# A change to a kernel

A Trainium2 kernel in raw Bass. Each change is traced through the code before it is run; then its result is given, and at the end why.

## The inputs

The reference program's inputs, by name, type and shape:

~~~text
x: float32 [6250, 48]
src: int32 [206250]
dst: int32 [206250]
edge_attr_40: float32 [206250, 40]
edge_weight: float32 [206250]
node_type_119: int32 [6250]
node_vec: float32 [6250]
L1_gnn_W1: float32 [48, 40]
L1_gnn_b1: float32 [48]
L1_gnn_W2: float32 [48, 48]
L1_gnn_b2: float32 [48]
L1_gnn_emb: float32 [119, 32]
L1_gnn_adaptW: float32 [32, 32]
L1_gnn_gamma: float32 [48]
L1_gnn_beta: float32 [48]
~~~

## The kernel

This version passes the check below. Parts that the changes do not touch are left out, as marked.

~~~python
from contextlib import ExitStack, contextmanager
import concourse.bass as bass
from concourse import mybir
F32 = mybir.dt.float32
BF16 = mybir.dt.bfloat16
I32 = mybir.dt.int32
U16 = mybir.dt.uint16
ALU = mybir.AluOpType
ACT = mybir.ActivationFunctionType
AX = mybir.AxisListType
P = 128
NODES = 6250
EDGES = 206250
C = 48
RA = 40
EM = 32
# ... lines 17 to 19 left out
NB = -(-NODES // P)
NN = NB * P
G = 16
SLOTS = 3
NT = -(-EDGES // (P * G))
K = NT * G
RW = C + 2
RG = 16
RS = 6
ROH = RS // 2
RT = -(-(K + NB) // RG)
RT += RT % 2
RC = RT * RG
RCP = -(-RC // P)
AW = 64
HG = G // 2
TW = EM + C + 1
# ... lines 37 to 44 stand in the diff
    return ap.unsqueeze(2).broadcast_to([ap.shape[0], ap.shape[1], n])
def wait_apart(e, sem, value, passed):
    e.wait_ge(sem, value)
    e.sem_inc(passed, 1)
def first_turn(i):
    return isinstance(i, int) and i == 0
def over_tiles(e, n, slots, *steps, beside=None, after={}):
    assert all(lag <= n % slots for _, lag in steps)
    for t in range(slots + n % slots):
        for step, lag in steps:
            if t >= lag:
                step(*divmod(t - lag, slots))
        if t in after:
            after[t]()
    with e.Fori(1, n // slots) as turn:
        for k in range(slots):
            for step, lag in steps:
                ahead, s = divmod(n % slots + k - lag, slots)
                step(turn + ahead if ahead else turn, s)
        if beside:
            beside(turn)
    if n - 1 in after:
        after[n - 1]()
    for t in range(n, n + max(lag for _, lag in steps)):
        for step, lag in steps:
            if t - lag < n:
                step(*divmod(t - lag, slots))
def tiles_of(s, n, slots):
    return (n - s + slots - 1) // slots
def build(nc, x, src, dst, edge_attr, edge_weight, node_type, node_vec, W1T, b1, W2T, b2,
          emb, embT, adaptWT, gamma, beta, out):
    table0 = nc.dram_tensor("table0", (NN, EM + C), F32).ap()
# ... lines 77 to 80 left out
    perm0 = nc.dram_tensor("perm0", (RC * P, RW), F32).ap()
    perm1 = nc.dram_tensor("perm1", (RC * P, RW), F32).ap()
    bucket_of = nc.dram_tensor("bucket_of", (2, P * RCP), I32).ap()
    ctx = ExitStack()
    with ctx:
        def sb(name, shape, dt=F32, to=ctx):
            return to.enter_context(nc.sbuf_tensor(name, shape, dt))
        def ps(name, shape, dt=F32, to=ctx):
            return to.enter_context(nc.psum_tensor(name, shape, dt))
        def sem(name, to=ctx):
            return to.enter_context(nc.semaphore(name))
        passed = sem("passed")
# ... lines 93 to 100 left out
        src_i = sb("src_i", [P, K], I32)
        dst_i = sb("dst_i", [P, K], I32)
# ... lines 103 to 106 left out
        near = sb("near", [P, 1], I32)
# ... lines 108 to 112 left out
        dinv = sb("dinv", [P, NB])
        type_e = sb("type_e", [P, NB, 2 * EM])
        x1 = sb("x1", [P, NB, C])
        z_i = sb("z_i", [P, NB], I32)
        src_cnt = sb("src_cnt", [P, NB])
        far_cnt = sb("far_cnt", [P, NB])
        w1 = sb("w1", [2 * RA, 2 * C])
        w2 = sb("w2", [2 * C + 1, 2 * C])
# ... lines 121 to 131 stand in the diff
            trow = sb("trow", [NEL, 2 * EM], F32, ph)
            hi_i = sb("hi_i", [P, K], I32, ph)
            lo_i = sb("lo_i", [P, K], I32, ph)
            lo16 = sb("lo16", [P, K], BF16, ph)
            hi16 = sb("hi16", [P, K], BF16, ph)
            oh_lo = sb("oh_lo", [P, 2, P, G], BF16, ph)
            oh_hi = sb("oh_hi", [P, 2, NB, G], BF16, ph)
            tab = sb("tab", [P, NB, EM + C], F32, ph)
            expo = sb("expo", [P, NB], F32, ph)
            deg1 = sb("deg1", [P, NB], F32, ph)
            dst_f = sb("dst_f", [P, K], F32, ph)
            low, high = sb("low", [P, NT], F32, ph), sb("high", [P, NT], F32, ph)
# ... lines 144 to 151 left out
            (src_in, dst_in, wl, types_in, tready, tstored, types_got, qready, wz, io, blank, consts, keyed,
             oh_ready, oh_used, counted, degs, roots, tabbed, stored, v, across, spread_done) = (
                sem(n, ph) for n in ("src_in", "dst_in", "wl", "types_in", "tready", "tstored", "types_got",
# ... lines 155 to 157 left out
            with nc.Block() as block:
                @block.sync
                def _(e):
                    e.dma_start(src_i[:, :], src).then_inc(src_in, 16)
                    e.dma_start(dst_i[:, :], dst).then_inc(dst_in, 16)
                    e.dma_start(weight[:, :], edge_weight).then_inc(wl, 16)
                    e.dma_start(x1[:, :, :], x.rearrange("(h l) c -> l h c", l=P)).then_inc(wl, 16)
# ... lines 165 to 170 left out
                    for k in range(2):
                        e.dma_start(w1[RA * k:RA * (k + 1), C * k:C * (k + 1)], W1T).then_inc(wl, 16)
                        e.dma_start(w2[C * k:C * (k + 1), C * k:C * (k + 1)], W2T).then_inc(wl, 16)
                        e.dma_start(w2[2 * C:2 * C + 1, C * k:C * (k + 1)], b2).then_inc(wl, 16)
                    e.wait_ge(blank, 1)
# ... lines 176 to 184 stand in the diff
                    e.dma_start(embt[:, :], embT).then_inc(types_in, 16)
                    e.dma_start(adt[:, :], adaptWT).then_inc(types_in, 16)
                    e.dma_start(trow[:, 0:EM], emb).then_inc(types_in, 16)
                    e.wait_ge(qready, 1)
                    e.activation(trow[:, EM:2 * EM], qps[:, :], ACT.Copy).then_inc(tready, 1)
# ... lines 190 to 193 left out
                    e.activation(tab[:, :, 0:EM], type_e[:, :, 0:EM], ACT.Copy).then_inc(tready, 1)
                @block.tensor
                def _(e):
# ... lines 197 to 203 left out
                    def count(i, s):
                        e.wait_ge(oh_ready, 2 * (2 * i + s + 1))
# ... lines 206 to 217 left out
                    e.transpose(turned[0:NT, 0, 0:P], low[:, :], ident[:, :]).then_inc(across, 1)
                    e.transpose(turned[0:NT, 1, 0:P], high[:, :], ident[:, :]).then_inc(across, 1)
# ... lines 220 to 224 left out
                def _(e):
# ... lines 226 to 229 left out
                    e.memset(zeros[:, :], 0.0).then_inc(blank, 1)
                    e.wait_ge(types_in, 64)
                    e.wait_ge(tstored, 16)
                    for h in range(NB):
                        e.indirect_dma_start(out=type_e[:, h, :], out_offset=None, in_=type_rows,
                                             in_offset=bass.IndirectOffsetOnAxis(ap=z_i[:, h:h + 1], axis=0)
# ... lines 236 to 242 stand in the diff
                    def done(ins):
                        ins.then_inc(v, 1)
                        steps[0] += 1
                        e.wait_ge(v, steps[0])
                    e.memset(w1[:, :], 0.0).then_inc(wz, 1)
                    e.memset(w2[:, :], 0.0).then_inc(wz, 1)
                    e.memset(zero16[:, :], 0.0)
                    e.memset(expo[:, :], -0.5)
# ... lines 251 to 253 left out
                    e.tensor_copy(number[:, :, :], bc_last(iota_f[:, :], G)).then_inc(keyed, 1)
# ... lines 255 to 257 left out
                    e.tensor_scalar(hi_i[:, :], src_i[:, :], 7, None, ALU.logical_shift_right).then_inc(consts, 1)
                    e.tensor_scalar(lo_i[:, :], src_i[:, :], P - 1, None, ALU.bitwise_and).then_inc(consts, 1)
# ... lines 260 to 263 left out
                    def onehots(i, s):
                        t = 2 * i + s
                        e.wait_ge(oh_used, t + 1)
                        e.tensor_tensor(oh_lo[:, s], number[:, :, :], bc_mid(lo16[:, bass.ds(t * G, G)], P),
                                        ALU.is_equal).then_inc(oh_ready, 1)
                        e.tensor_tensor(oh_hi[:, s], number[:, 0:NB, :],
                                        bc_mid(hi16[:, bass.ds(t * G, G)], NB),
                                        ALU.is_equal).then_inc(oh_ready, 1)
                    over_tiles(e, NT, 2, (onehots, 0))
                    by_tile = dst_f[:, :].rearrange("p (t g) -> p t g", g=G)
                    e.wait_ge(dst_in, 16)
                    done(e.tensor_copy(dst_f[:, :], dst_i[:, :]))
                    e.wait_ge(counted, 1)
# ... lines 277 to 288 stand in the diff
                    e.wait_ge(across, 2)
                    done(e.tensor_reduce(ends2[0:NT, 0:1], turned[0:NT, 0, 0:P], AX.X, ALU.min))
                    done(e.tensor_reduce(ends2[0:NT, 1:2], turned[0:NT, 1, 0:P], AX.X, ALU.max))
                    done(e.tensor_tensor(ends2[0:NT, 1:2], ends2[0:NT, 1:2], ends2[0:NT, 0:1], ALU.subtract))
                    for k in range(2):
                        done(e.tensor_scalar(diag[0:NT, k, :], ident[0:NT, 0:NT], ends2[0:NT, k:k + 1], None,
                                             ALU.mult))
                    e.wait_ge(spread_done, 2)
                    done(e.tensor_copy(win_f[:, :], spread_w[:, 0, 0:NT]))
                    done(e.tensor_copy(win_i[:, :], win_f[:, :]))
                    done(e.tensor_reduce(worst[:, :], spread_w[:, 1, 0:NT], AX.X, ALU.max))
                    done(e.tensor_scalar(near[:, :], worst[:, :], float(P), None, ALU.is_lt))
                    done(e.tensor_tensor(d_off[:, :].rearrange("p (t g) -> p t g", g=G), by_tile,
                                         bc_last(win_f[:, :], G), ALU.subtract))
        @contextmanager
        def only(e, general):
            if not general:
                yield
                return
            flag = e.value_load(near[0:1, 0:1], min_val=0, max_val=1)
# ... lines 309 to 316 stand in the diff
                self.cid = sb("cid" + tag, [P, RCP], F32, ph)
                self.cmp = sb("cmp" + tag, [P, RCP, NB], F32, ph)
# ... lines 319 to 326 stand in the diff
            def tensor(self, e):
# ... lines 328 to 338 stand in the diff
                steps = [0]
                def done(ins):
                    ins.then_inc(self.v, 1)
                    steps[0] += 1
                    e.wait_ge(self.v, steps[0])
                done(e.memset(start[:, NB:SW], 0.0))
                e.wait_ge(self.summed, 2)
                done(e.tensor_scalar(tot_i[:, :], pref[:, 1, 0:NB], float(P - 1), None, ALU.add))
                done(e.tensor_scalar(tot_i[:, :], tot_i[:, :], 7, None, ALU.logical_shift_right))
                done(e.tensor_copy(chunks[:, :], tot_i[:, :]))
                done(e.tensor_tensor_scan(ends[:, :], chunks[:, :], chunks[:, :], 0.0, ALU.add,
                                          ALU.bypass))
                done(e.tensor_tensor(start[:, 0:NB], ends[:, :], chunks[:, :], ALU.subtract))
                done(e.tensor_scalar(start[:, 0:NB], start[:, 0:NB], float(P), -1.0, ALU.mult,
                                     ALU.add))
                e.wait_ge(self.cid_in, 1)
                done(e.tensor_tensor(cmp[:, :, :], bc_last(cid[:, :], NB), bc_mid(ends[:, :], RCP), ALU.is_ge))
                done(e.tensor_reduce(bof[:, :], cmp[:, :, :], AX.X, ALU.add))
# ... lines 357 to 362 stand in the diff
            done(e.tensor_tensor_scan(run[:, :], mask[:, :], mask[:, :], start[:, bass.ds(h, 1)], ALU.add,
                                      ALU.bypass))
            done(e.copy_predicated(pos[:, :], mask[:, :], run[:, :]))
        def rows_of_places(e, pos, a, b, done):
            done(e.tensor_copy(a[:, :], pos[:, :]))
            done(e.tensor_scalar(b[:, :], a[:, :], P - 1, 4, ALU.bitwise_and, ALU.logical_shift_left))
            done(e.tensor_scalar(pos_i[:, :], a[:, :], 7, RG - 1, ALU.logical_shift_right, ALU.bitwise_and))
# ... lines 370 to 376 stand in the diff
                mask = sb("mask" + tag, [P, K], U16, ph)
# ... lines 378 to 384 stand in the diff
                        steps = [0]
                        def done(ins):
                            ins.then_inc(v, 1)
                            steps[0] += 1
                            e.wait_ge(v, steps[0])
                        with only(e, True):
                            done(e.tensor_scalar(key_i[:, :], node[:, :], 7, None, ALU.logical_shift_right))
                            done(e.tensor_copy(key[:, :], key_i[:, :]))
                            for h in range(NB):
                                done(e.tensor_scalar(run[:, :], key[:, :], float(h), 0.0, ALU.is_equal,
                                                     ALU.add, accum_out=far_cnt[:, h:h + 1]))
# ... lines 396 to 398 left out
                            with e.Fori(0, NB) as h:
                                own = [0]
                                def in_turn(ins):
                                    ins.then_inc(turn, 1)
                                    own[0] += 1
                                    e.wait_ge(turn, 3 * h + own[0])
                                    e.sem_inc(passed, 1)
                                place_bucket(e, h, (key, mask, run, pos), in_turn)
                            rows_of_places(e, pos, key_i, run[:, :].bitcast(I32), done)
# ... lines 408 to 410 left out
                    @block.tensor
                    def _(e):
                        with only(e, True):
                            e.wait_ge(counts, 1)
                            starts.tensor(e)
# ... lines 416 to 422 stand in the diff
                rows = sb("rows" + tag, [P, RS, RG, RW], F32, ph)
                part = sb("part" + tag, [P, RS, 3, RG, RW], BF16, ph)
                onehot = sb("onehot" + tag, [P, ROH, P, RG], BF16, ph)
                low16 = sb("low16" + tag, [P, RS, RG], BF16, ph)
                btab = sb("btab" + tag, [1, P * RCP], I32, ph)
                rows_in = [sem(f"rows_in{s}" + tag, ph) for s in range(RS)]
                keyed, bt_in, oh_ready, used, high, rested, mid, lowp, summed = (
                    sem(n + tag, ph) for n in ("keyed_r", "bt_in", "oh_ready2", "used", "high", "rested", "mid", "lowp",
                                               "summed2"))
                rows_d = perm.rearrange("(t p g) c -> t p (g c)", p=P, g=RG)
# ... lines 433 to 435 left out
                with nc.Block() as block:
                    @block.sync
                    def _(e):
# ... lines 439 to 443 left out
                        with only(e, general):
                            e.dma_start(btab[:, :], bucket_of[which:which + 1, :]).then_inc(bt_in, 16)
                            over_tiles(e, RT, RS, (load, 0))
                            e.wait_ge(summed, 1)
                    @block.scalar
                    def _(e):
                        def high_part(i, s):
# ... lines 451 to 453 left out
                            e.activation(part[:, s, 0], rows[:, s], ACT.Copy).then_inc(high, 1)
# ... lines 455 to 460 left out
                    def _(e):
                        def take(i, s):
                            e.wait_ge(high, RS * i + s + 1)
# ... lines 464 to 468 left out
                    def _(e):
                        def onehots(i, s):
# ... lines 471 to 473 left out
                            e.tensor_tensor(onehot[:, s % ROH], number[:, :, :], bc_mid(low16[:, s, :], P),
                                            ALU.is_equal).then_inc(oh_ready, 1)
# ... lines 476 to 479 left out
                        with only(e, general):
                            over_tiles(e, RT, RS, (onehots, 1), (low_part, 2))
                            e.wait_ge(summed, 1)
# ... lines 483 to 486 left out
                    def _(e):
                        regs = [e.alloc_register(f"bucket{g}" + tag) for g in range(2 * RG)]
                        flat = acc[:, :, :].rearrange("p b c -> p (b c)")
                        at = []
                        def tile(i, s):
# ... lines 492 to 494 left out
                            e.wait_ge(oh_ready, RS * i + s + 1)
                            e.wait_ge(lowp, RS * i + s + 1)
                            for g in range(RG):
                                for k in range(3):
                                    mm = e.matmul(flat[:, bass.ds(at[s % 2 * RG + g], RW)], onehot[:, s % ROH, :, g],
# ... lines 500 to 502 left out
                        with only(e, general):
                            for b in range(7):
                                e.matmul(acc[:, b, :], zero16[:, 0:P], zero16[:, :], start=True, stop=False,
                                         skip_group_check=True)
                            e.wait_ge(bt_in, 16)
                            over_tiles(e, RT, RS, (tile, 0))
                            for b in range(7):
# ... lines 510 to 522 stand in the diff
            e.tensor_tensor(val, val, bc_last(mean, C), ALU.subtract).then_inc(centred, 1)
        def variance(e, done, squares, var, ask):
            done(e.tensor_reduce(var, squares, AX.X, ALU.add))
# ... lines 526 to 532 stand in the diff
            sidx = sb("sidx0", [P, SLOTS, G], I32, ph)
            ecomp = sb("ecomp0", [P, SLOTS, G * EM], F32, ph)
            onehot = sb("onehot0", [P, SLOTS, G, P], F32, ph)
            key = sb("key_s", [P, K], F32, ph)
            key_i = sb("key_is", [P, K], I32, ph)
            mask = sb("mask_s", [P, K], U16, ph)
            run = sb("run_s", [P, K], F32, ph)
            pos = sb("pos_s", [P, K], F32, ph)
            sums = ps("sums0", [P, SLOTS, 512], F32, ph)
# ... lines 542 to 551 stand in the diff
                    steps = [0]
                    def done(ins):
                        ins.then_inc(v, 1)
                        steps[0] += 1
                        e.wait_ge(v, steps[0])
                    def indices(i, s, far):
                        cols = bass.ds((SLOTS * i + s) * G, G)
                        if not first_turn(i):
                            e.wait_ge((scattered if far else gathered)[s], 16 * G * i)
                        e.tensor_copy(gidx[:, s, :], src_i[:, cols]).then_inc(idx_ready, 1)
                        if far:
                            e.tensor_copy(sidx[:, s, :], pos_i[:, cols]).then_inc(idx_ready, 1)
                            e.tensor_copy(slot[:, s, :, EM + C], dst_lo[:, cols]).then_inc(idx_ready, 1)
                    def near_onehot(i, s):
                        if not first_turn(i):
                            e.wait_ge(summed, SLOTS * (i - 1) + s + 1)
                        e.tensor_tensor(onehot[:, s], bc_mid(iota_f[:, :], G),
                                        bc_last(d_off[:, bass.ds((SLOTS * i + s) * G, G)], P),
                                        ALU.is_equal).then_inc(oh_ready, 1)
                    def add_window(i, s):
                        t = SLOTS * i + s
                        first = e.value_load(win_i[0:1, bass.ds(t, 1)], min_val=0, max_val=NN - 1)
                        e.wait_ge(summed, t + 1)
                        if not first_turn(i) or t > 0:
                            e.wait_ge(added, t)
                        at = accT[:, bass.ds(first, P)]
                        e.tensor_tensor(at, at, sums[0:C, s, 0:P], ALU.add).then_inc(added, 1)
                    def cutoff():
                        rounded, turns, whole = pos, run, key_i
                        e.tensor_scalar(turns[:, :], weight[:, :], 1.0 / (2 * CUTOFF), None,
                                        ALU.mult).then_inc(conv, 1)
                        e.wait_ge(conv, 1)
                        e.tensor_copy(whole[:, :], turns[:, :]).then_inc(conv, 1)
                        e.wait_ge(conv, 2)
                        e.tensor_copy(rounded[:, :], whole[:, :]).then_inc(conv, 1)
                        e.wait_ge(conv, 3)
                        e.tensor_tensor(turns[:, :], turns[:, :], rounded[:, :], ALU.subtract).then_inc(conv, 1)
                        e.wait_ge(sq, 1)
                        e.tensor_tensor(turns[:, :], turns[:, :], turns[:, :], ALU.mult).then_inc(sq, 1)
                        e.wait_ge(sq, 2)
                        e.tensor_scalar(turns[:, :], turns[:, :], -1.0, 1.0, ALU.mult, ALU.add).then_inc(sq, 1)
                        e.wait_ge(sq, 3)
                        e.scalar_tensor_tensor(weight[:, :], weight[:, :], CUTOFF, turns[:, :], ALU.is_lt,
                                               ALU.mult).then_inc(sq, 1)
                        e.wait_ge(sq, 4)
                    e.memset(slot[:, :, :, EM + C:EM + RW], 0.0).then_inc(lo_ready, 1)
                    e.wait_ge(lo_ready, 1)
                    is_near = e.value_load(near[0:1, 0:1], min_val=0, max_val=1)
# ... lines 600 to 605 left out
                    with e.If(is_near == 1):
# ... lines 607 to 614 left out
                        def place(turn):
                            own = [0]
                            def in_turn(ins):
                                ins.then_inc(turn_done, 1)
                                own[0] += 1
                                e.wait_ge(turn_done, 3 * PB * (turn - 1) + own[0])
# ... lines 621 to 628 left out
                def _(e):
                    def tile(i, s):
                        t = SLOTS * i + s
                        e.wait_ge(gathered[s], 16 * G * (i + 1))
                        e.wait_ge(oh_ready, t + 1)
                        if not first_turn(i):
                            e.wait_ge(added, SLOTS * (i - 1) + s + 1)
# ... lines 636 to 638 left out
                        mm.then_inc(summed, 1)
                    is_near = e.value_load(near[0:1, 0:1], min_val=0, max_val=1)
                    with e.If(is_near == 1):
                        starts.tensor(e)
                        over_tiles(e, NT, SLOTS, (tile, 0))
                @block.scalar
                def _(e):
                    e.wait_ge(conv, 4)
                    e.activation(run[:, :], run[:, :], ACT.Sin, scale=3.1415925).then_inc(sq, 1)
                    def compact_rows(i, s):
                        e.wait_ge(gathered[s], 16 * G * (i + 1))
                        if not first_turn(i):
                            e.wait_ge(estored[s], 16 * i)
                        e.activation(ecomp[:, s, :].rearrange("p (g c) -> p g c", c=EM),
                                     slot[:, s, :, 0:EM], ACT.Copy).then_inc(compact, 1)
# ... lines 654 to 672 stand in the diff
                def _(e):
                    def gather(i, s, far):
                        t = SLOTS * i + s
                        if not first_turn(i):
                            e.wait_ge(compact, t - SLOTS + 1)
                            if not far:
                                e.wait_ge(summed, t - SLOTS + 1)
                        wait_apart(e, idx_ready, (3 if far else 1) * (t + 1), passed)
                        for g in range(G):
                            e.indirect_dma_start(out=slot[:, s, g, 0:EM + C], out_offset=None, in_=table0,
# ... lines 683 to 685 left out
                    def scatter(i, s):
                        wait_apart(e, gathered[s], 16 * G * (i + 1), passed)
                        for g in range(G):
                            e.indirect_dma_start(out=perm0,
                                                 out_offset=bass.IndirectOffsetOnAxis(ap=sidx[:, s, g:g + 1],
                                                                                      axis=0),
                                                 in_=slot[:, s, g, EM:EM + RW], in_offset=None
                                                 ).then_inc(scattered[s], 16)
                    starts.pool(e)
                    e.wait_ge(lo_ready, 1)
                    is_near = e.value_load(near[0:1, 0:1], min_val=0, max_val=1)
                    with e.If(is_near == 1):
                        over_tiles(e, NT, SLOTS, (lambda i, s: gather(i, s, False), 0))
# ... lines 699 to 705 stand in the diff
        agg = sb("agg0", [P, NB, RW], F32, agg_ctx)
        reduce_rows(0, perm0, agg, "a", True)
        with ExitStack() as ph:
            tmp = sb("tmp0", [P, NB, C], F32, ph)
            tab = sb("tab1", [P, NB, TW], F32, ph)
# ... lines 711 to 713 left out
            expo = sb("expo0", [P, NB], F32, ph)
            back = ps("back", [P, 2, 512], F32, ph)
            (turned, taken, v, centred, squared, ask, answer, typed, tabbed, highs, rested, mids, lows, padded,
             stored) = (
                sem(n, ph) for n in ("turned_t", "taken_t", "v0", "centred0", "squared0", "ask0", "answer0",
                                     "typed0", "tabbed0", "highs0", "rested0", "mids0", "lows0", "padded0",
                                     "stored0"))
            with nc.Block() as block:
                @block.tensor
                def _(e):
                    is_near = e.value_load(near[0:1, 0:1], min_val=0, max_val=1)
# ... lines 725 to 734 left out
                def _(e):
                    steps = [0]
                    def done(ins):
                        ins.then_inc(v, 1)
                        steps[0] += 1
                        e.wait_ge(v, steps[0])
                    is_near = e.value_load(near[0:1, 0:1], min_val=0, max_val=1)
# ... lines 742 to 759 left out
                    def second_table(k, a, b):
# ... lines 761 to 763 left out
                        e.tensor_tensor(tab[:, a:b, EM:EM + C], xs, bc_last(nv[:, a:b], C),
                                        ALU.mult).then_inc(tabbed, 1)
# ... lines 766 to 775 left out
                def _(e):
                    e.activation(tab[:, :, 0:EM], type_e[:, :, EM:2 * EM], ACT.Copy).then_inc(typed, 1)
                    e.activation(tab[:, :, EM + C], nv[:, :], ACT.Copy).then_inc(typed, 1)
                    e.wait_ge(typed, 2)
                    def square(k, a, b):
                        e.wait_ge(centred, k + 1)
                        e.activation(tmp[:, a:b, :], x1[:, a:b, :], ACT.Square).then_inc(squared, 1)
                    def high_part(k, a, b):
                        e.wait_ge(tabbed, k + 1)
                        e.activation(prt[:, a:b, 0:TW], tab[:, a:b, :], ACT.Copy).then_inc(highs, 1)
# ... lines 786 to 790 left out
                def _(e):
                    e.memset(prt[:, :, 3 * TW:PW], 0.0).then_inc(padded, 1)
                    for k, (a, b) in enumerate(PARTS):
                        e.wait_ge(ask, k + 1)
                        e.tensor_tensor(mean[:, a:b], var[:, a:b], expo[:, a:b], ALU.pow).then_inc(answer, 1)
                @block.sync
                def _(e):
                    e.wait_ge(padded, 1)
                    for k, (a, b) in enumerate(PARTS):
                        e.wait_ge(lows, k + 1)
                        e.dma_start(parts1[P * a:P * b, :].rearrange("(h l) c -> l h c", l=P),
                                    prt[:, a:b, :]).then_inc(stored, 16)
                    with only(e, True):
                        e.dma_start(table1.rearrange("(h l) c -> l h c", l=P), tab[:, :, :]
                                    ).then_inc(stored, 16)
# ... lines 806 to 812 stand in the diff
            win = sb("win", [P, SLOTS, PW], BF16, ph)
            got = sb("got", [P, SLOTS, G, TW], F32, ph)
            msg = sb("msg", [P, SLOTS, G, RW], F32, ph)
            gidx = sb("gidx1", [P, SLOTS, G], I32, ph)
            sidx = sb("sidx1", [P, SLOTS, G], I32, ph)
# ... lines 818 to 821 left out
            prod = sb("prod", [P, G, EM], F32, ph)
# ... lines 823 to 829 left out
            gathered = [sem(f"gathered{s}b", ph) for s in range(SLOTS)]
            scattered = [sem(f"scattered{s}b", ph) for s in range(SLOTS)]
            ea_in = [sem(f"ea_in{s}", ph) for s in range(SLOTS)]
            (idx_ready, ones_ready, turned, turned_sb, hidden, hidden_sb, gated, gate_used, msg_ready, own,
             oh_ready, oh_turned, oh_sb, picked, picked_sb) = (
                sem(n + "b", ph) for n in ("idx_ready", "ones_ready", "turned", "turned_sb", "hidden",
# ... lines 836 to 847 left out
            with nc.Block() as block:
                @block.sync
                def _(e):
                    def program(is_near):
                        def load(i, s):
                            t = SLOTS * i + s
                            if is_near:
                                first = e.value_load(win_i[0:1, bass.ds(t, 1)], min_val=0, max_val=NN - 1)
# ... lines 856 to 861 left out
                            if is_near:
                                e.dma_start(win[:, s, :], parts1[bass.ds(first, P), :]).then_inc(ea_in[s], 16)
# ... lines 864 to 866 left out
                def _(e):
                    e.wait_ge(ones_ready, 1)
                    def program(is_near):
# ... lines 870 to 912 left out
                        def tile(i, s):
                            e.wait_ge(ea_in[s], (48 if is_near else 32) * (i + 1))
                            if is_near:
                                e.wait_ge(oh_ready, SLOTS * i + s + 1)
# ... lines 917 to 976 left out
                def _(e):
                    e.memset(hid[2 * C:2 * C + 1, :, :], 1.0).then_inc(ones_ready, 1)
                    def program(is_near):
                        def indices(i, s):
# ... lines 981 to 984 left out
                            e.tensor_copy(sidx[:, s, :], pos_i[:, cols]).then_inc(idx_ready, 1)
                            if not is_near:
                                e.tensor_copy(gidx[:, s, :], dst_i[:, cols]).then_inc(idx_ready, 1)
                        def onehots(i, s):
# ... lines 989 to 991 left out
                            e.tensor_tensor(onehot[:, s], number[:, :, :],
                                            bc_mid(d_off[:, bass.ds(t * G, G)], P),
                                            ALU.is_equal).then_inc(oh_ready, 1)
                        def messages(i, s):
                            t = SLOTS * i + s
                            cols = bass.ds(t * G, G)
                            e.wait_ge(ea_in[s], (48 if is_near else 32) * (i + 1))
# ... lines 999 to 1003 left out
                            e.tensor_tensor(prod[:, :, :], es[:, s, :].rearrange("p (g c) -> p g c", c=EM),
                                            got[:, s, :, 0:EM], ALU.mult).then_inc(own, 1)
                            e.wait_ge(own, own0 + 1)
                            e.tensor_reduce(logit[:, :], prod[:, :, :], AX.X, ALU.add).then_inc(own, 1)
                            e.wait_ge(own, own0 + 2)
                            for hf in range(2):
                                gs = slice(hf * HG, (hf + 1) * HG)
                                e.wait_ge(gated, 2 * t + hf + 1)
                                e.tensor_tensor(val[:, hf], gate[:, hf, 0:HG * C].rearrange(
                                    "p (g c) -> p g c", c=C), bc_last(logit[:, gs], C),
                                    ALU.add).then_inc(gate_used, 1)
                            e.wait_ge(gate_used, 2 * t + 2)
                            for hf in range(2):
                                gs = slice(hf * HG, (hf + 1) * HG)
                                e.tensor_tensor(val[:, hf], val[:, hf], got[:, s, gs, EM:EM + C],
                                                ALU.mult).then_inc(own, 1)
# ... lines 1020 to 1022 left out
                            for hf in range(2):
                                gs = slice(hf * HG, (hf + 1) * HG)
                                e.tensor_tensor(msg[:, s, gs, 0:C], val[:, hf],
                                                bc_last(weight[:, bass.ds(t * G + hf * HG, HG)], C),
                                                ALU.mult).then_inc(msg_ready, 1)
                            e.tensor_copy(msg[:, s, :, C], src_lo[:, cols]).then_inc(msg_ready, 1)
                            e.tensor_copy(msg[:, s, :, C + 1], got[:, s, :, EM + C]).then_inc(msg_ready, 1)
                            e.wait_ge(msg_ready, 4 * t + 2)
                        if is_near:
                            over_tiles(e, NT, SLOTS, (onehots, 0), (indices, 1), (messages, 1))
                        else:
                            over_tiles(e, NT, SLOTS, (indices, 0), (messages, 1))
# ... lines 1035 to 1041 stand in the diff
                            for g in range(G):
                                e.indirect_dma_start(out=got[:, s, g, :], out_offset=None, in_=table1,
                                                     in_offset=bass.IndirectOffsetOnAxis(
                                                         ap=gidx[:, s, g:g + 1], axis=0)
                                                     ).then_inc(gathered[s], 16)
                        def scatter(i, s):
                            t = SLOTS * i + s
                            e.wait_ge(idx_ready, (1 if is_near else 2) * (t + 1))
# ... lines 1050 to 1060 left out
                        for s in range(SLOTS):
                            e.wait_ge(scattered[s], 16 * G * tiles_of(s, NT, SLOTS))
                    both_ways(e, program)
        with ExitStack() as ph:
# ... lines 1065 to 1070 left out
            expo = sb("expo1", [P, NB], F32, ph)
            v, shifted, ready, stored = (sem(n, ph) for n in ("v1", "shifted1", "ready1", "stored1"))
            centred, squared, ask, answer = ([sem(n + k, ph) for k in ("x", "y")] for n in (
                "centred1", "squared1", "ask1", "answer1"))
            with nc.Block() as block:
                @block.vector
                def _(e):
                    steps = [0]
                    def done(ins):
                        ins.then_inc(v, 1)
                        steps[0] += 1
                        e.wait_ge(v, steps[0])
# ... lines 1083 to 1103 left out
                    def scale(k, a, b):
                        ys = y[:, a:b, :]
                        e.wait_ge(answer[1], k + 1)
                        e.tensor_tensor(ys, ys, bc_last(mean[:, a:b], C), ALU.mult).then_inc(ready, 1)
# ... lines 1108 to 1117 left out
                def _(e):
                    e.tensor_tensor(x_bet[:, :, :], x1[:, :, :], bc_mid(bet[:, :], NB), ALU.add
                                    ).then_inc(shifted, 1)
                    def inverse_root(norm):
                        def step(k, a, b):
                            e.wait_ge(ask[norm], k + 1)
                            e.tensor_tensor(mean[:, a:b], var[:, a:b], expo[:, a:b],
                                            ALU.pow).then_inc(answer[norm], 1)
# ... lines 1126 to 1128 left out
                def _(e):
                    full = NODES // P
                    for k, (a, b) in enumerate(PARTS):
                        e.wait_ge(ready, k + 1)
                        b = min(b, full)
                        e.dma_start(out[a * P:b * P, :].rearrange("(h l) c -> l h c", l=P),
                                    y[:, a:b, :]).then_inc(stored, 16)
                    e.dma_start(out[full * P:NODES, :], y[0:NODES - full * P, full, :]).then_inc(stored, 16)
                    e.wait_ge(stored, 16 * len(PARTS) + 16)
def kernel(**inputs):
# ... lines 1139 to 1146 left out
    def by_tile(v, fill=0):
# ... lines 1148 to 1175 left out
~~~

## The check

Each version is built for the chip and then run in the instruction-level simulator with its race detector on. The run must end, and the outputs must be finite and agree with the reference within bounds. A version can fail by a data race, a semaphore race, a deadlock, NaN or inf, wrong values, a read of memory that it has not written, or a refusal by the build. The simulator fills memory that was never written with NaN and refuses most reads of bytes that still belong to an earlier tile.

## Change 1, to the kernel above

~~~diff
--- before.py
+++ after.py
@@ -37,8 +37,7 @@
 PW = -(-3 * TW // 256) * 256
 PB = 2
 SW = PB * (NT // SLOTS - 1)
-CLEARS = NT // SLOTS - 1
-CW = RC * RW // CLEARS
+TAIL = RT - NT
 def bc_mid(ap, n):
     return ap.unsqueeze(1).broadcast_to([ap.shape[0], n, ap.shape[1]])
 def bc_last(ap, n):
@@ -121,11 +120,14 @@
         b1c = sb("b1c", [2 * C, 1])
         gam = sb("gam", [P, C])
         bet = sb("bet", [P, C])
-        zeroed = sem("zeroed")
-        zeros = sb("zeros", [P, CW])
-        def clear(e, perm, k, sem_):
-            flat = perm.rearrange("(p r) c -> p (r c)", p=P)
-            e.dma_start(flat[:, bass.ds(CW * k, CW)], zeros[:, :]).then_inc(sem_, 16)
+        zeros = sb("zeros", [P, RG * RW])
+        PART = -(-NB // 4)
+        PARTS = [(a, min(a + PART, NB)) for a in range(0, NB, PART)]
+        def in_waves(*stages):
+            for wave in range(len(PARTS) + len(stages) - 1):
+                for j, stage in enumerate(stages):
+                    if stage and 0 <= wave - j < len(PARTS):
+                        stage(wave - j, *PARTS[wave - j])
         with ExitStack() as ph:
             embt = sb("embt", [EM, NEL], F32, ph)
             adt = sb("adt", [EM, EM], F32, ph)
@@ -176,9 +178,11 @@
                     e.dma_start(parts1[NN:NN + P, :], zeros[:, 0:PW // 2].bitcast(BF16)
                                 ).then_inc(wl, 16)
                     e.wait_ge(wl, 16 * 14)
-                    e.wait_ge(tabbed, 1)
-                    e.dma_start(table0.rearrange("(h l) c -> l h c", l=P), tab[:, :, :]).then_inc(stored, 16)
-                    e.wait_ge(stored, 16)
+                    for k, (a, b) in enumerate(PARTS):
+                        e.wait_ge(tabbed, k + 1)
+                        e.dma_start(table0[P * a:P * b, :].rearrange("(h l) c -> l h c", l=P),
+                                    tab[:, a:b, :]).then_inc(stored, 16)
+                    e.wait_ge(stored, 16 * len(PARTS))
                 @block.scalar
                 def _(e):
                     e.dma_start(z_i[:, :], node_type).then_inc(types_in, 16)
@@ -236,7 +240,8 @@
                                              ).then_inc(types_got, 16)
                     e.wait_ge(types_got, 16 * NB)
                     e.wait_ge(degs, 1)
-                    e.tensor_tensor(dinv[:, :], deg1[:, :], expo[:, :], ALU.pow).then_inc(roots, 1)
+                    for a, b in PARTS:
+                        e.tensor_tensor(dinv[:, a:b], deg1[:, a:b], expo[:, a:b], ALU.pow).then_inc(roots, 1)
                 @block.vector
                 def _(e):
                     steps = [0]
@@ -277,12 +282,13 @@
                     e.tensor_scalar(deg1[:, :], deg[:, 0:NB], 1.0, None, ALU.add).then_inc(degs, 1)
                     e.memset(ones[:, :], 1.0)
                     done(e.tensor_reduce(low[:, :], by_tile, AX.X, ALU.min))
-                    e.wait_ge(roots, 1)
+                    done(e.tensor_reduce(high[:, :], by_tile, AX.X, ALU.max))
                     e.wait_ge(wl, 16 * 14)
                     e.wait_ge(tready, 2)
-                    e.tensor_tensor(tab[:, :, EM:EM + C], x1[:, :, :], bc_last(dinv[:, :], C),
-                                    ALU.mult).then_inc(tabbed, 1)
-                    done(e.tensor_reduce(high[:, :], by_tile, AX.X, ALU.max))
+                    for k, (a, b) in enumerate(PARTS):
+                        e.wait_ge(roots, k + 1)
+                        e.tensor_tensor(tab[:, a:b, EM:EM + C], x1[:, a:b, :], bc_last(dinv[:, a:b], C),
+                                        ALU.mult).then_inc(tabbed, 1)
                     e.tensor_scalar(below[:, :], iota_f[:, :], iota_p[:, 0:1], None, ALU.is_gt)
                     e.tensor_copy(src_cnt[:, :], cntp[:, 0:NB])
                     e.tensor_copy(src_lo[:, :], lo_i[:, :])
@@ -309,8 +315,11 @@
             with e.If(flag == 0):
                 yield
         class Starts:
-            def __init__(self, which, count, tag, ph):
-                self.which, self.count = which, count
+            def __init__(self, which, count, perm, tag, ph):
+                self.which, self.count, self.perm = which, count, perm
+                self.last_f = sb("last_f" + tag, [P, NB], F32, ph)
+                self.last_i = sb("last_i" + tag, [P, 2, NB], I32, ph)
+                self.last_row = sb("last_row" + tag, [P, SW], I32, ph)
                 self.tot_i = sb("tot_i" + tag, [P, NB], I32, ph)
                 self.chunks = sb("chunks" + tag, [P, NB], F32, ph)
                 self.ends = sb("ends" + tag, [P, NB], F32, ph)
@@ -319,8 +328,8 @@
                 self.bof = sb("bof" + tag, [P, RCP], F32, ph)
                 self.bof_i = sb("bof_i" + tag, [P, RCP], I32, ph)
                 self.pref = ps("pref" + tag, [P, 2, 512], F32, ph)
-                self.v, self.summed, self.cid_in, self.bst = (
-                    sem(n + tag, ph) for n in ("vs", "summed", "cid_in", "bst"))
+                self.v, self.summed, self.cid_in, self.bst, self.cleared = (
+                    sem(n + tag, ph) for n in ("vs", "summed", "cid_in", "bst", "cleared"))
             def pool(self, e):
                 e.iota(self.cid[:, :], [[1, RCP]], base=0, channel_multiplier=RCP,
                        allow_small_or_imprecise_dtypes=True).then_inc(self.cid_in, 1)
@@ -328,11 +337,21 @@
                 for k, by in enumerate((below, ones)):
                     e.matmul(self.pref[:, k, 0:NB], by[:, :], self.count[:, :], start=True,
                              stop=True).then_inc(self.summed, 1)
-            def sync(self, e):
-                e.wait_ge(self.v, 11)
+            def clear_tail(self, e):
+                tail = self.perm[NT * G * P:RC * P, :].rearrange("(t p g) c -> t p (g c)", p=P, g=RG)
+                for t in range(TAIL):
+                    e.dma_start(tail[t], zeros[:, :]).then_inc(self.cleared, 16)
+            def clear_last(self, e, h):
+                e.wait_ge(self.v, self.STEPS)
+                first = e.value_load(self.last_row[0:1, bass.ds(h, 1)], min_val=0, max_val=(RC - RG) * P + RG - 1)
+                e.dma_start(self.perm[bass.ds(first, P, RG), :], zeros[:, 0:RW]).then_inc(self.cleared, 16)
+            def store(self, e, buckets):
+                e.wait_ge(self.v, self.STEPS)
                 e.dma_start(bucket_of[self.which:self.which + 1, :].rearrange("o (p q) -> (o p) q", q=RCP),
                             self.bof_i[:, :]).then_inc(self.bst, 16)
                 e.wait_ge(self.bst, 16)
+                e.wait_ge(self.cleared, 16 * (TAIL + buckets))
+            STEPS = 18
             def vector(self, e):
                 tot_i, chunks, ends, cid, cmp = self.tot_i, self.chunks, self.ends, self.cid, self.cmp
                 bof, bof_i, pref = self.bof, self.bof_i, self.pref
@@ -357,6 +376,15 @@
                 done(e.tensor_scalar(bof[:, :], bof[:, :], float(NB - 1), float(AW), ALU.min, ALU.mult))
                 done(e.tensor_copy(bof_i[:, :], bof[:, :]))
                 done(e.tensor_tensor(start[:, 0:NB], start[:, 0:NB], pref[:, 0, 0:NB], ALU.add))
+                last_f, last_i, last_row = self.last_f, self.last_i, self.last_row
+                done(e.memset(last_row[:, NB:SW], 0))
+                done(e.tensor_scalar(last_f[:, :], ends[:, :], -1.0, 0.0, ALU.add, ALU.max))
+                done(e.tensor_copy(last_i[:, 0, :], last_f[:, :]))
+                done(e.tensor_scalar(last_i[:, 1, :], last_i[:, 0, :], RG - 1, None, ALU.bitwise_and))
+                done(e.tensor_scalar(last_i[:, 0, :], last_i[:, 0, :], 4, 11, ALU.logical_shift_right,
+                                     ALU.logical_shift_left))
+                done(e.tensor_tensor(last_row[:, 0:NB], last_i[:, 0, :], last_i[:, 1, :], ALU.bitwise_or))
+                assert steps[0] == self.STEPS
         def place_bucket(e, h, tiles, done):
             key, mask, run, pos = tiles
             done(e.tensor_scalar(mask[:, :], key[:, :], iota_f[:, bass.ds(h, 1)], None, ALU.is_equal))
@@ -370,7 +398,7 @@
             done(e.tensor_tensor(pos_i[:, :], pos_i[:, :], b[:, :], ALU.bitwise_or))
             done(e.tensor_scalar(a[:, :], a[:, :], 11, 11, ALU.logical_shift_right, ALU.logical_shift_left))
             done(e.tensor_tensor(pos_i[:, :], pos_i[:, :], a[:, :], ALU.bitwise_or))
-        def far_places(which, node, tag):
+        def far_places(which, node, perm, tag):
             with ExitStack() as ph:
                 key = sb("key" + tag, [P, K], F32, ph)
                 key_i = sb("key_i" + tag, [P, K], I32, ph)
@@ -378,7 +406,7 @@
                 run = sb("run" + tag, [P, K], F32, ph)
                 pos = sb("pos" + tag, [P, K], F32, ph)
                 v, turn, counts = (sem(n + tag, ph) for n in ("v", "turn", "counts"))
-                starts = Starts(which, far_cnt, tag, ph)
+                starts = Starts(which, far_cnt, perm, tag, ph)
                 with nc.Block() as block:
                     @block.vector
                     def _(e):
@@ -416,7 +444,10 @@
                     @block.sync
                     def _(e):
                         with only(e, True):
-                            starts.sync(e)
+                            starts.clear_tail(e)
+                            with e.Fori(0, NB) as h:
+                                starts.clear_last(e, h)
+                            starts.store(e, NB)
         def reduce_rows(which, perm, result, tag, general):
             with ExitStack() as ph:
                 acc = ps("acc" + tag, [P, 7, 512], F32, ph)
@@ -510,13 +541,6 @@
                                 mm = e.matmul(acc[:, b, :], zero16[:, 0:P], zero16[:, :], start=False,
                                               stop=True, skip_group_check=True)
                             mm.then_inc(summed, 1)
-        PART = -(-NB // 4)
-        PARTS = [(a, min(a + PART, NB)) for a in range(0, NB, PART)]
-        def in_waves(*stages):
-            for wave in range(len(PARTS) + len(stages) - 1):
-                for j, stage in enumerate(stages):
-                    if stage and 0 <= wave - j < len(PARTS):
-                        stage(wave - j, *PARTS[wave - j])
         def center(e, done, val, mean, centred):
             done(e.tensor_reduce(mean, val, AX.X, ALU.add))
             done(e.tensor_scalar(mean, mean, 1.0 / C, None, ALU.mult))
@@ -526,7 +550,7 @@
             e.tensor_scalar(var, var, 1.0 / C, EPS, ALU.mult, ALU.add).then_inc(ask, 1)
         agg_ctx = ExitStack()
         accT = sb("accT", [C, NN + P], F32, agg_ctx)
-        far_places(0, dst_i, "a")
+        far_places(0, dst_i, perm0, "a")
         with ExitStack() as ph:
             slot = sb("slot0", [P, SLOTS, G, EM + RW], F32, ph)
             gidx = sb("gidx0", [P, SLOTS, G], I32, ph)
@@ -542,10 +566,10 @@
             gathered = [sem(f"gathered{s}a", ph) for s in range(SLOTS)]
             scattered = [sem(f"scattered{s}a", ph) for s in range(SLOTS)]
             estored = [sem(f"estored{s}a", ph) for s in range(SLOTS)]
-            idx_ready, lo_ready, compact, oh_ready, summed, added, v, turn_done, cleared0, conv, sq = (
+            idx_ready, lo_ready, compact, oh_ready, summed, added, v, turn_done, conv, sq = (
                 sem(n + "a", ph) for n in ("idx_ready", "lo_ready", "compact", "oh_ready_n", "summed_n",
-                                           "added", "vp", "turn_p", "cleared0", "conv", "sq"))
-            starts = Starts(1, src_cnt, "s", ph)
+                                           "added", "vp", "turn_p", "conv", "sq"))
+            starts = Starts(1, src_cnt, perm1, "s", ph)
             with nc.Block() as block:
                 @block.vector
                 def _(e):
@@ -654,19 +678,21 @@
                     over_tiles(e, NT, SLOTS, (compact_rows, 0))
                 @block.sync
                 def _(e):
-                    is_near = e.value_load(near[0:1, 0:1], min_val=0, max_val=1)
-                    with e.If(is_near == 0):
-                        for k in range(CLEARS):
-                            clear(e, perm0, k, cleared0)
-                        e.wait_ge(cleared0, 16 * CLEARS)
                     def store(i, s):
                         t = SLOTS * i + s
                         e.wait_ge(compact, t + 1)
                         e.dma_start(src_emb[:, bass.ds(t * (G * EM), G * EM)], ecomp[:, s, :]
                                     ).then_inc(estored[s], 16)
-                    over_tiles(e, NT, SLOTS, (store, 0), beside=lambda turn: clear(e, perm1, turn - 1, zeroed))
+                    def clear_some(turn):
+                        for b in range(PB):
+                            starts.clear_last(e, PB * (turn - 1) + b)
+                    is_near = e.value_load(near[0:1, 0:1], min_val=0, max_val=1)
                     with e.If(is_near == 1):
-                        starts.sync(e)
+                        starts.clear_tail(e)
+                        over_tiles(e, NT, SLOTS, (store, 0), beside=clear_some)
+                        starts.store(e, SW)
+                    with e.If(is_near == 0):
+                        over_tiles(e, NT, SLOTS, (store, 0))
                     for s in range(SLOTS):
                         e.wait_ge(estored[s], 16 * tiles_of(s, NT, SLOTS))
                 @block.gpsimd
@@ -699,7 +725,6 @@
                         for s in range(SLOTS):
                             e.wait_ge(gathered[s], 16 * G * tiles_of(s, NT, SLOTS))
                     with e.If(is_near == 0):
-                        e.wait_ge(cleared0, 16 * CLEARS)
                         over_tiles(e, NT, SLOTS, (lambda i, s: gather(i, s, True), 0), (scatter, 1))
                         for s in range(SLOTS):
                             e.wait_ge(scattered[s], 16 * G * tiles_of(s, NT, SLOTS))
@@ -806,7 +831,7 @@
                         e.wait_ge(stored, 16 * len(PARTS) + 16)
                     e.wait_ge(stored, 16 * len(PARTS))
         agg_ctx.close()
-        far_places(1, src_i, "b")
+        far_places(1, src_i, perm1, "b")
         with ExitStack() as ph:
             ea = sb("ea", [P, SLOTS, G * RA], F32, ph)
             es = sb("es", [P, SLOTS, G * EM], F32, ph)
@@ -1035,7 +1060,6 @@
                     both_ways(e, program)
                 @block.gpsimd
                 def _(e):
-                    e.wait_ge(zeroed, 16 * CLEARS)
                     def program(is_near):
                         def gather(i, s):
                             wait_apart(e, idx_ready, 2 * (SLOTS * i + s + 1), passed)
~~~

### Trace

1. The diff, hunk by hunk.
 - Constants: `CLEARS`, `CW` go; `TAIL = RT - NT` comes.
 - `zeros` shrinks to `[P, RG * RW]`; `clear` and `zeroed` go; `PARTS`, `in_waves` move up.
 - Setup: `table0` stores, `pow` and the scaling of `tab` go by parts (`roots`, `tabbed`, `stored`); the `high` reduce moves earlier.
 - `Starts`: new `last_f`, `last_i`, `last_row`, `cleared`, `clear_tail`, `clear_last`, `store`, six vector steps.
 - `far_places` takes `perm` and clears in its sync block.
 - Phase 0 sync: `perm1` clearing only in the near branch; `cleared0` goes, with the gpsimd waits on `cleared0` and `zeroed`.

2. Constants. NODES 6250 gives NB = 49 and NN = 6272. EDGES 206250 gives NT = 101 and K = 1616. RT is 105, made even: 106; RC = 1696; TAIL = 5; SW = 2 * 32 = 64; RW = 50. `zeros` is 128 x 800. `zeros[:, 0:PW // 2]` needs 128 columns (PW = 256), so that reader still fits. SBUF falls by 7400 bytes per partition there, against 844 for the three new tiles.

3. Setup by parts. PART = 13, so PARTS = (0,13), (13,26), (26,39), (39,49). GpSimd issues four `pow`, raising `roots` to 4; vector waits 1, 2, 3, 4 and raises `tabbed` likewise; sync waits `tabbed` at `k + 1` and finally `stored` at 64, matching four increments of 16. Does a part's store read the embedding half too early? Vector waits `tready` at 2 before the first part, so a `tabbed` increment implies it. Does moving `high` disturb counts of `v`? Low then high remain consecutive `done` calls and the scaling never raised `v`. The unseen tensor wait therefore meets the same numbers. Closed.

4. `STEPS = 18`. Counting in `vector`: memset 1, tot_i 2 and 3, chunks 4, ends 5, start 6 and 7, cmp 8, bof 9 and 10, bof_i 11, start 12. The new ones are memset 13, last_f 14, copy 15, and 16, shifts 17, or 18. The assertion holds, and `wait_ge(self.v, self.STEPS)` covers both `last_row` and `bof_i`. The operands are int32 in SBUF on VectorE for the bit operations, and the Trainium skill's page on DVE operands says those are exact in raw-bit mode.

5. Addresses. A place `a` goes to row `(a >> 11 << 11) | ((a & 127) << 4) | ((a >> 7) & 15)`. For last chunk c, `last_row` is `(c >> 4 << 11) | (c & 15)`, and `bass.ds(first, P, RG)` adds 16 * lane: exactly the chunk's 128 rows. The maximum 215055 + 127 * 16 = 217087 is the last row of 217088. In bounds.

6. Are all unscattered rows cleared? With all 206848 padded places counted, the chunk total is at least 1616, so every chunk below 1616 is full or is some bucket's last. `clear_tail` starts at row 101 * 2048 = 206848, chunk 1616, and covers five blocks of 2048 to 217088. The padding's fill values are in lines left out, but every column is scattered, so `pos` must match some bucket. Empty buckets give the previous last chunk, or chunk 0 through the max. Coverage closes.

7. Counts and waiting. Near: `beside` runs for turns 1 to 32 with b = 0, 1, hence h = 0..63: 64 clears plus 5 tail, and `store(e, SW)` waits 16 * 69. Far: `Fori(0, NB)` gives 49 + 5, and `store(e, NB)` waits 16 * 54. Both are full totals, so intermediate sums cannot mislead. In far mode the clearing is waited for inside its own block, before the scatter's block, which closes the removed `cleared0`. In near mode phase 0 clears `perm1` and the scatter into it is phases later, which closes `zeroed`.

8. Deadlock? In turn 1 sync waits `v` at 18; vector's starts need `summed` from `starts.tensor`, issued before the tensor's tiles, and `cid_in` from `starts.pool`, issued before gpsimd's gathers. The vector call is in lines left out, but `place(1)` needs `start` by then. No cycle appears.

9. Do two clears write the same DRAM bytes? `last_row[:, NB:SW]` is memset to 0, so in near mode h = 49..63 give `first` = 0 fifteen times: rows 0, 16, ..., 2032 of `perm1` each time. Between these is only `wait_ge(self.v, 18)`, already true, and nothing waits on `cleared` until `store`. h = 49 is in turn 25 (b = 1) and h = 50 in turn 26; h = 50 and 51 share one turn, so two DMAs to identical rows can go out with nothing but a `value_load` and a satisfied wait between.

10. A second overlap. `clear_tail` writes all chunks from 1616 up. Rounding 49 buckets up adds about half a chunk each, so the final bucket's last chunk typically lies past 1616, and its `clear_last` writes rows already given to a tail DMA. In far mode this follows the tail directly; in near mode three tiles of prologue and the `v` wait lie between, but no wait on `cleared`.

11. Does the queue order them? The Trainium skill's page on DMA says descriptors of one queue start in order but a later one may complete its write before an earlier one, and that the completion semaphore is the ordering available. So these are write-write pairs that nothing orders. All write zeros, so values would be right on any order. The old `clear` used disjoint column ranges `CW * k`, so the passing version never had such a pair; its scatters hit distinct rows. Whether the detector resolves register-held DRAM rows, or counts one queue's DMAs as ordered, is not shown.

12. Weighing. Counts, addresses, coverage and the setup split all close. What stays open is the overlapping zero writes, certain in near mode for h = 49..63. If the detector judges them as written, a data race on `perm1` is met first; otherwise the version should pass, values being unaffected. The forecast leans to the race, with real room for a pass.

Verdict before the run: it fails with a data race (chance of passing: 45 in 100).

### Result

The version failed with a data race.

~~~text
RaceCondition: Single-core race (core 0)
WRITE(perm1) without proper synchronization with prior op WRITE(perm1) that updates cleareds to 880, but this WRITE only waited on cleareds >= 848. Both are SDMA packets (numbered per (queue, engine) ring, over the whole run, in the order their producers registered them): prior is packets on HWDGE queue of SP (qSPDynamicHW) engines 0,1,2,3,4,5,6,7,8,9,10,11,12,13,14,15 (#154 on engine 0); current is packets on HWDGE queue of SP (qSPDynamicHW) engines 0,1,2,3,4,5,6,7,8,9,10,11,12,13,14,15 (#158 on engine 0): same ring (engine 0), but no packet from #154 up to (not including) #158 carries DMB or [cut]
Prior Instruction I-1687 :  SP DMACopy out=[dt.float32@perm1_set:R[SP_tmp_1685][[800, 128], [1, 50]], R64[SP_bcreg1_lo:SP_bcreg1_hi]] in=[dt.float32@zeros_set:[[800, 128], [1, 50]], R64[SP_bcreg1_lo:SP_bcreg1_hi]] queue=qSPDynamicHW mode=Copy oob_is_err=True cce_op=AluOpType.bypass single_packet=False ant_dge_precooked=True  update:S[cleareds]+=16
Current Instruction I-1666 :  SP DMACopy out=[dt.float32@perm1_set:R[SP_tmp_1664][[800, 128], [1, 50]], R64[SP_bcreg1_lo:SP_bcreg1_hi]] in=[dt.float32@zeros_set:[[800, 128], [1, 50]], R64[SP_bcreg1_lo:SP_bcreg1_hi]] queue=qSPDynamicHW mode=Copy oob_is_err=True cce_op=AluOpType.bypass single_packet=False ant_dge_precooked=True  update:S[cleareds]+=16
~~~

## Trying a fix

Step 9 found it: `cleareds` 880 is 16 * (5 + 50), so #154 is the h = 49 write (b = 1) and #158 is h = 50. Each `clear_last` needs a wait on every earlier clear; placed there, it also closes step 10's tail overlap in both modes.

~~~diff
--- before.py
+++ after.py
@@ -344,4 +344,5 @@
             def clear_last(self, e, h):
                 e.wait_ge(self.v, self.STEPS)
+                e.wait_ge(self.cleared, 16 * h + 16 * TAIL)
                 first = e.value_load(self.last_row[0:1, bass.ds(h, 1)], min_val=0, max_val=(RC - RG) * P + RG - 1)
                 e.dma_start(self.perm[bass.ds(first, P, RG), :], zeros[:, 0:RW]).then_inc(self.cleared, 16)
~~~

Before clear h, exactly TAIL + h transfers have been issued, so 16 * h + 16 * TAIL is their full total and is reachable; later increments are issued after the wait. The final totals 1104 and 864 stay. Both modes are covered. The new risks are a register-held wait value on the sync engine, a form already used with `compact`, and a later fault that the early stop hid. A pass is likely. Chance of passing: 84 in 100.

The patched version passed the check.

The run confirms that ordering the clears ends the report, though it was not run on a chip. The patch cures the fault with more order than needed. "Each `clear_last` needs a wait on every earlier clear" is too strong: clears of distinct rows need none, and their overlap is given up. Clearing once per bucket (h below `NB`) would remove the padding's repeats, but not those of empty buckets or the tail.

## Why change 1 failed

The DMA page's rule decides: one queue does not order its writes; the completion semaphore does. Before, disjoint columns protected `clear`.

The 848 likely comes through tile 82's `compact`, behind tile 79's `estored`: that semaphore write lands after 5 + 48 = 53 earlier clears.

By the code a chip would lose nothing: both writes copy zeros, and `store` waits for all 69 before any scatter. Only the checker objects.

The trace in hindsight. The verdict before the run was right, and step 9 decided it. Step 9 is false in "Between these is only `wait_ge(self.v, 18)`": between h = 49 and h = 50 stand three stores, each with its `compact` wait; the description holds only inside a turn. Step 10 is false in "three tiles of prologue": `range(slots + n % slots)` is 3 + 2 = 5, and turn 1 stores three more tiles before its first clear. Step 11's "pairs that nothing orders" is too wide: by the same account of the 848, the waits on the stores also cover, in near mode, the five tail blocks and every clear issued two or more turns earlier. The tail overlap of step 10 was not reported; how far the last chunks reach depends on data, and the patched version's wait orders those pairs too.

The result settles step 11's doubt: the detector resolves register-held rows and does not by itself take one ring as order between two writes. Step 8 leaned on left-out lines for the vector call, and the run got past that point.

To carry over. When a loop of DMA writes takes its addresses from a padded table, check whether the padding entries repeat an address; being on one queue does not order repeated writes. On an HWDGE queue, as here, the later one needs a wait that implies the earlier has landed, on its own semaphore or on one ordered after it, and this check asks for it even if both write the same zeros.
